# Two-layer masked graph attention over graph pairs with split fp16 matmuls

A Trainium2 kernel in raw Bass, and a series of changes to it. Each change is traced through the code, then its result is given.

The kernel handles two graphs per pair and runs one hand-written program for each of the sync, gpsimd, scalar, vector and tensor engines inside one `nc.Block()`. The static lists `TENSOR_PLAN` and `PLAN` interleave the first layer's masked softmax attention with the second layer's adjacency-weighted relation, over `TURNS = PAIRS + 2` turns. Outside the setup products, operands are kept as fp16 high and low halves, each product takes the three `SPLIT` terms into PSUM, and the sync queue transposes halves by DMA. At startup six weight matrices pass through the three `stage` buffers, which borrow the bytes of `rv`, `rq` and `x_res[:, 1, :, :]`. Only explicit semaphore counts order the engines and the DMA queues.

## The inputs

The reference program's inputs, by name, type and shape:

~~~text
x: float32 [64, 256, 512]
adj: float32 [256, 256]
L0_gnn_Wq: float32 [512, 512]
L0_gnn_bq: float32 [512]
L0_gnn_Wk: float32 [512, 512]
L0_gnn_bk: float32 [512]
L0_gnn_Wv: float32 [512, 512]
L0_gnn_bv: float32 [512]
L1_gnn_Wq: float32 [512, 512]
L1_gnn_Wk: float32 [512, 512]
L1_gnn_Wv: float32 [512, 512]
~~~

## The kernel

This version passes the check below.

~~~python
import concourse.bass as bass
from concourse import mybir
from contextlib import ExitStack
def adjacency_attention_two_layers(
    nc: bass.Bass,
    x: bass.AP,
    adj: bass.AP,
    wq0: bass.AP,
    bq0: bass.AP,
    wk0: bass.AP,
    bk0: bass.AP,
    wv0: bass.AP,
    bv0: bass.AP,
    wq1: bass.AP,
    wk1: bass.AP,
    wv1: bass.AP,
    out: bass.AP,
):
    fp32 = mybir.dt.float32
    fp16 = mybir.dt.float16
    ALU = mybir.AluOpType
    ACT = mybir.ActivationFunctionType
    GRAPHS, N, D = x.shape
    HEADS, HD = 8, 64
    P = 128
    PAIRS = GRAPHS // 2
    TOK = 2 * N
    TILES = TOK // P
    NT = N // P
    KT = D // P
    UNITS = 2 * HEADS
    EPS = 1e-5
    WS = 32.0
    QS = -WS * HD ** -0.5
    SCORE = -1.0 / (QS * WS * HD ** 0.5)
    MASK = 1.0e9 / SCORE
    SPLIT = ((0, 0), (0, 1), (1, 0))
    BIG = 3.0e38
    RING = 4
    SLOTS = [("q", 0, 0), ("rel", 1, 2), ("k", 0, 0), ("v", 0, 0), ("v", 1, 0), ("out", 0, 2), ("v", 2, 0),
             ("v", 3, 0), ("out", 1, 2), ("q", 1, 0), ("out", 2, 2), ("k", 1, 0), ("out", 3, 2), ("q", 2, 0),
             ("k", 2, 0), ("rv", 0, 1), ("rv", 1, 1), ("q", 3, 0), ("rv", 2, 1), ("rv", 3, 1), ("rq", 0, 1),
             ("rq", 1, 1), ("rq", 2, 1), ("rq", 3, 1), ("k", 3, 0), ("rel", 0, 1)]
    PERIOD = len(SLOTS)
    SCORED = [5, 8, 13, 16, 19, 22, 26, 28]
    MULTIPLIED = [9, 10, 12, 13, 17, 18, 20, 21, 23, 24, 26, 27, 29, 30, 31, 32]
    BESIDE = {1: [("squares", 0, 2), ("rel_scale", 0, 2)],
              2: [("residual", 2, 1), ("rel_split", 0, 2)],
              4: [("squares", 1, 2), ("rel_scale", 1, 2)],
              5: [("rel_split", 1, 2)],
              8: [("residual", 3, 1)],
              9: [("ln1_stats", 0, 1), ("ln1_stats", 1, 1)],
              10: [("ln1_stats", 2, 1), ("ln1_stats", 3, 1), ("ln1_power", 0, 1)],
              12: [("ln1_scale", 0, 1), ("ln1_apply", 0, 1), ("ln1_split", 0, 1), ("ln1_apply", 1, 1),
                   ("ln1_split", 1, 1), ("ln1_apply", 2, 1), ("ln1_split", 2, 1), ("ln1_apply", 3, 1),
                   ("ln1_split", 3, 1), ("ln0_stats", 0, -1), ("ln0_stats", 1, -1)],
              13: [("ln0_stats", 2, -1), ("ln0_stats", 3, -1), ("ln0_power", 0, -1)],
              16: [("ln0_scale", 0, -1)],
              17: [("residual", 0, 0)],
              18: [("ln0_apply", 0, -1), ("ln0_split", 0, -1), ("ln0_apply", 1, -1), ("ln0_split", 1, -1)],
              21: [("ln0_apply", 2, -1), ("ln0_split", 2, -1)],
              23: [("residual", 1, 0)],
              24: [("ln0_apply", 3, -1), ("ln0_split", 3, -1)]}
    LOADS = {13: [("x_res", 0, 0), ("x_res", 1, 0)], 14: [("x_res", 2, 0), ("x_res", 3, 0)],
             1: [("x_in", 0, -1), ("x_in", 1, -1)], 2: [("x_in", 2, -1), ("x_in", 3, -1)]}
    def on(at, steps):
        return [(kind, n, slot // PERIOD) for slot, kind, n in steps if slot % PERIOD == at]
    FIRST, SECOND = [(slot, 2 * j) for j, slot in enumerate(SCORED)], [(slot + 1, 2 * j + 1) for j, slot in enumerate(SCORED)]
    BY_UNIT = sorted(FIRST + SECOND)
    ENDED = [slot + 1 for slot in SCORED[1::2]]
    def tensor_slot(at):
        return (on(at, [(slot, "scores", n) for slot, n in FIRST]) + [SLOTS[at]]
                + on(at, [(slot, "pv", n) for n, slot in enumerate(MULTIPLIED)]))
    def other_slot(at):
        steps = on(at, [(slot + 1, "norm", m) for m, slot in enumerate(MULTIPLIED[3::4])])
        kind, n, back = SLOTS[at - 1]
        before = [(kind, n, back + (at == 0))]
        if kind == "v":
            steps += before
        steps += on(at, [(slot, "mask", n) for slot, n in FIRST])
        if kind != "v":
            steps += before
        steps += on(at, [(slot - 1, "mask", n) for slot, n in SECOND])
        steps += on(at, [(slot + 1, "inverse", m) for m, slot in enumerate(ENDED)])
        steps += BESIDE.get(at, [])
        for slot, n in BY_UNIT:
            steps += on(at, [(slot, "exp", n), (slot, "split", n)])
        return steps + LOADS.get(at, [])
    TENSOR_PLAN = [step for at in range(PERIOD) for step in tensor_slot(at)]
    PLAN = [step for at in range(PERIOD) for step in other_slot(at)]
    TURNS = PAIRS + 2
    PROJECT = [(kind, n) for kind, n, _ in SLOTS if kind in ("q", "k", "v")]
    RELATE = [(kind, n) for back in (1, 2) for kind, n, b in SLOTS if b == back]
    HALVED = [st for st in RELATE if st[0] in ("rq", "rv")]
    NPC, NRC, NRH = len(PROJECT), len(RELATE), len(HALVED)
    REL_LAST = RELATE.index(("rel", 1)) + 1
    SETUP = [st for st in RELATE if st[0] in ("rq", "rv") or st == ("rel", 0)]
    NSETUP = len(SETUP)
    def unit(u):
        return u // 4, (u % 4) // 2, u % 2
    xv = x.rearrange("(n g) (t p) d -> n p (g t) d", g=2, p=P)
    ov = out.rearrange("(n g) (t p) d -> n p (g t) d", g=2, p=P)
    ctx = ExitStack()
    with ctx:
        def sb(name, shape, dt=fp32):
            return ctx.enter_context(nc.sbuf_tensor(name, shape, dt))
        def bank(name, shape):
            return ctx.enter_context(nc.psum_tensor(name, shape, fp32))
        def sem(name):
            return ctx.enter_context(nc.semaphore(name))
        wq = sb("wq", [P, 2, KT, D], fp16)
        wk = sb("wk", [P, 2, KT, D], fp16)
        wv = sb("wv", [P, 2, KT, D], fp16)
        wm = sb("wm", [P, 2, KT, D], fp16)
        wvt = sb("wvt", [P, 2, KT, D], fp16)
        bq = sb("bq", [P, KT])
        bk = sb("bk", [P, KT])
        bv = sb("bv", [P, D])
        ident = sb("ident", [P, P])
        mask = sb("mask", [P, NT, N])
        adj_t = sb("adj_t", [P, NT, N])
        half = sb("half", [P, TILES])
        x_in = sb("x_in", [P, TILES, D])
        h = sb("h", [P, 2, D])
        h_halves = sb("h_halves", [P, TILES, 2, D], fp16)
        h0t = sb("h0t", [P, 2, 2, KT, TOK], fp16)
        q_st = sb("q_st", [P, KT, 2, TOK], fp16)
        k_st = sb("k_st", [P, KT, 2, TOK], fp16)
        v_sum = sb("v_sum", [P, 2, D])
        v = sb("v", [P, 2, 2, TILES, D], fp16)
        x_res = sb("x_res", [P, 2, TILES, D])
        masked = sb("masked", [P, 2, NT, N])
        neg_max = sb("neg_max", [P, 2, NT])
        probs = sb("probs", [P, 2, NT, N])
        halves = sb("halves", [P, RING, 2, NT * N], fp16)
        row_sum = sb("row_sum", [P, 2, TILES, 2])
        row_inv = sb("row_inv", [P, 2, TILES, 2])
        probs_t = sb("probs_t", [P, RING, 2, NT, NT, P], fp16)
        attn = sb("attn", [P, 2, TILES * 2, HD])
        h1t = sb("h1t", [P, 2, KT, TOK], fp16)
        rq = sb("rq", [P, 2, KT, TOK], fp16)
        rv = sb("rv", [P, 2, TILES, D], fp16)
        rel = sb("rel", [P, 2, NT, N])
        rel_halves = sb("rel_halves", [P, 2, 2, NT * N], fp16)
        rel_t = sb("rel_t", [P, 2, 2, NT, NT, P], fp16)
        sq_sum = sb("sq_sum", [P, 2, NT])
        sq_pow = sb("sq_pow", [P, 2, NT])
        sq_work = sb("sq_work", [P, NT])
        rel_inv = sb("rel_inv", [P, 2, NT])
        result = sb("result", [P, 2, D])
        adj_in = result[:, 0, :].rearrange("p (t n) -> p t n", t=NT)
        stats = sb("stats", [P, 2, TILES, 6])
        moments = sb("moments", [P, 2, TILES, 2])
        var = sb("var", [P, 2, TILES])
        guess = sb("guess", [P, 2, TILES])
        ln_work = sb("ln_work", [P, 2, TILES])
        rstd = sb("rstd", [P, 2, TILES])
        shift = sb("shift", [P, 2, TILES])
        S = [bank(f"S{i}", [P, NT, N]) for i in range(2)]
        O = [bank(f"O{i}", [P, TILES * 2, HD]) for i in range(2)]
        PB = [bank(f"PB{i}", [P, TOK]) for i in range(2)]
        RB = [bank(f"RB{i}", [P, TOK]) for i in range(2)]
        x_loaded = [sem(f"x_loaded{t}") for t in range(TILES)]
        res_loaded = [sem(f"res_loaded{i}") for i in range(2)]
        w_loaded = [sem(f"w_loaded{i}") for i in range(6)]
        small_loaded = sem("small_loaded")
        adj_loaded = sem("adj_loaded")
        stored = [sem(f"stored{i}") for i in range(2)]
        consts_ready = sem("consts_ready")
        ident_zero = sem("ident_zero")
        w_high = sem("w_high")
        w_low = sem("w_low")
        scaled = sem("scaled")
        setup_product = sem("setup_product")
        setup_high = sem("setup_high")
        setup_done = sem("setup_done")
        p_product = sem("p_product")
        p_high = sem("p_high")
        p_done = sem("p_done")
        v_low = sem("v_low")
        scored = sem("scored")
        maxed = sem("maxed")
        exped = sem("exped")
        halved_high = sem("halved_high")
        halved_low = sem("halved_low")
        turned = [sem(f"turned{i}") for i in range(RING)]
        summed = sem("summed")
        inverted = sem("inverted")
        normed = sem("normed")
        residual = sem("residual")
        settled = sem("settled")
        r_product = sem("r_product")
        r_high = sem("r_high")
        r_done = sem("r_done")
        squared = sem("squared")
        rel_guess = sem("rel_guess")
        rel_steps = sem("rel_steps")
        rel_scale = sem("rel_scale")
        rel_high = sem("rel_high")
        rel_low = sem("rel_low")
        rel_turned = [sem(f"rel_turned{i}") for i in range(2)]
        ln_steps = [sem(f"ln_steps{i}") for i in range(2)]
        ln_var = [sem(f"ln_var{i}") for i in range(2)]
        ln_guess = [sem(f"ln_guess{i}") for i in range(2)]
        ln_scale = [sem(f"ln_scale{i}") for i in range(2)]
        ln_done = [sem(f"ln_done{i}") for i in range(2)]
        h_high = [sem(f"h_high{i}") for i in range(2)]
        h_low = [sem(f"h_low{i}") for i in range(2)]
        h_turned = [[sem(f"h_turned{i}_{t}") for t in range(TILES)] for i in range(2)]
        block = ctx.enter_context(nc.Block())
        def as_weight(buffer):
            return buffer[:, :, :, :].rearrange("p a k t -> p (a k t)").bitcast(fp32)\
                                     .rearrange("p (k t) -> p k t", k=KT)
        stage = [as_weight(rv), as_weight(rq), x_res[:, 1, :, :]]
        def need(eng, semaphore, value):
            if value > 0:
                eng.wait_ge(semaphore, value)
        def pairs(plan):
            for turn in range(TURNS):
                for kind, n, back in plan:
                    if kind in ("rv", "rq", "rel") and turn - back == -1 and (kind, n) in SETUP:
                        yield "setup_" + kind, n, turn - back
                    elif 0 <= turn - back < PAIRS:
                        yield kind, n, turn - back
        @block.sync
        def _(sp):
            def turn_h(layer, n, pair):
                sp.wait_ge(h_low[layer], TILES * pair + n + 1)
                dst = h0t[:, pair % 2] if layer == 0 else h1t
                cols = dst[:, :, :, n * P:(n + 1) * P].rearrange("p a k t -> p (a k) t")
                sp.dma_start_transpose(cols, h_halves[:, n, :, :].rearrange("p a d -> p (a d)"))\
                    .then_inc(h_turned[layer][n], 16)
            for t in range(TILES):
                sp.dma_start(x_in[:, t, :], xv[0][:, t, :]).then_inc(x_loaded[t], 16)
            for n, w in enumerate((wq0, wk0, wv0)):
                sp.dma_start(stage[n], w.rearrange("(t p) n -> p t n", p=P)).then_inc(w_loaded[n], 16)
            sp.dma_start(adj_in, adj.rearrange("(t p) n -> p t n", p=P)).then_inc(adj_loaded, 16)
            for n in range(TILES):
                turn_h(0, n, 0)
            for n, w in enumerate((wv1, wq1, wk1)):
                sp.wait_ge(w_low, n + 1)
                sp.dma_start(stage[n], w.rearrange("(t p) n -> p t n", p=P)).then_inc(w_loaded[3 + n], 16)
            for kind, n, p in pairs(PLAN):
                if kind == "x_in" and p > 0:
                    sp.wait_ge(ln_done[0], TILES * (p - 1) + n + 1)
                    sp.dma_start(x_in[:, n, :], xv[p][:, n, :]).then_inc(x_loaded[n], 16)
                elif kind == "x_res":
                    if p == 1 and n == 0:
                        sp.wait_ge(setup_done, NSETUP)
                    need(sp, r_done, NRC * (p - 2) + RELATE.index(("out", n)) + 1)
                    sp.dma_start(x_res[:, p % 2, n, :], xv[p][:, n, :]).then_inc(res_loaded[p % 2], 16)
                elif kind == "split":
                    sp.wait_ge(halved_low, UNITS * p + n + 1)
                    sp.dma_start_transpose(
                        probs_t[:, n % RING, :, :, :, :].rearrange("p h i j q -> p (h i j) q"),
                        halves[:, n % RING, :, :].rearrange("p h k -> p (h k)")).then_inc(turned[n % RING], 16)
                elif kind == "ln0_split" and p > 0:
                    need(sp, p_product, NPC * (p - 1))
                    turn_h(0, n, p)
                elif kind == "ln1_split":
                    if p > 0:
                        sp.wait_ge(r_product, NRC * (p - 1) + REL_LAST)
                    turn_h(1, n, p)
                elif kind == "rel_split":
                    sp.wait_ge(rel_low, 2 * p + n + 1)
                    need(sp, r_product, NRC * p)
                    sp.dma_start_transpose(
                        rel_t[:, n, :, :, :, :].rearrange("p h i j q -> p (h i j) q"),
                        rel_halves[:, n, :, :].rearrange("p h k -> p (h k)")).then_inc(rel_turned[n], 16)
                elif kind == "out":
                    sp.wait_ge(r_done, NRC * p + RELATE.index(("out", n)) + 1)
                    sp.dma_start(ov[p][:, n, :], result[:, n % 2, :]).then_inc(stored[n % 2], 16)
            for i in range(2):
                sp.wait_ge(stored[i], 16 * PAIRS * TILES // 2)
        @block.gpsimd
        def _(pool):
            nc.gpsimd.memset(ident[:, :], 0.0).then_inc(ident_zero, 1)
            nc.gpsimd.memset(half[:, :], -0.5).then_inc(consts_ready, 1)
            pool.wait_ge(ident_zero, 1)
            nc.gpsimd.affine_select(out=ident[:, :], in_=ident[:, :], compare_op=ALU.not_equal, fill=1.0,
                                    base=0, pattern=[[-1, P]], channel_multiplier=1).then_inc(consts_ready, 1)
            pool.wait_ge(consts_ready, 2)
            def ln_power(layer, count):
                pool.wait_ge(ln_var[layer], count)
                nc.gpsimd.tensor_tensor(guess[:, layer, :], var[:, layer, :], half[:, :],
                                        ALU.pow).then_inc(ln_guess[layer], 1)
            def h_low_half(layer, n, pair):
                pool.wait_ge(h_high[layer], TILES * pair + n + 1)
                nc.gpsimd.tensor_tensor(h_halves[:, n, 1, :], h[:, n % 2, :],
                                        h_halves[:, n, 0, :], ALU.subtract).then_inc(h_low[layer], 1)
            ln_power(0, 1)
            for n in range(TILES):
                h_low_half(0, n, 0)
            for kind, n, p in pairs(PLAN):
                if kind == "v":
                    pool.wait_ge(p_high, NPC * p + PROJECT.index((kind, n)) + 1)
                    nc.gpsimd.tensor_tensor(v[:, p % 2, 1, n, :], v_sum[:, n % 2, :], v[:, p % 2, 0, n, :],
                                            ALU.subtract).then_inc(v_low, 1)
                elif kind == "split":
                    pool.wait_ge(halved_high, UNITS * p + n + 1)
                    nc.gpsimd.tensor_tensor(halves[:, n % RING, 1, :],
                                            probs[:, n % 2, :, :].rearrange("p t n -> p (t n)"),
                                            halves[:, n % RING, 0, :], ALU.subtract).then_inc(halved_low, 1)
                elif kind == "ln0_power" and p > 0:
                    ln_power(0, p + 1)
                elif kind == "ln1_power":
                    ln_power(1, p + 1)
                elif kind == "ln0_split" and p > 0:
                    h_low_half(0, n, p)
                elif kind == "ln1_split":
                    h_low_half(1, n, p)
                elif kind == "residual":
                    if n == 0:
                        pool.wait_ge(res_loaded[p % 2], 16 * TILES * (p // 2 + 1))
                    pool.wait_ge(normed, KT * p + n + 1)
                    cols = x_res[:, p % 2, :, n * P:(n + 1) * P]
                    nc.gpsimd.tensor_tensor(cols, cols,
                                            attn[:, n % 2, :, :].rearrange("p (t e) d -> p t (e d)", e=2),
                                            ALU.add).then_inc(residual, 1)
                elif kind == "rel_scale":
                    pool.wait_ge(squared, 2 * p + n + 1)
                    nc.gpsimd.tensor_tensor(sq_pow[:, n, :], sq_sum[:, n, :], half[:, 0:NT],
                                            ALU.pow).then_inc(rel_guess, 1)
        @block.scalar
        def _(act):
            act.dma_start(bq[:, :], bq0.rearrange("(m p) -> p m", p=P),
                          allow_slow_non_contiguous=True).then_inc(small_loaded, 16)
            act.dma_start(bk[:, :], bk0.rearrange("(m p) -> p m", p=P),
                          allow_slow_non_contiguous=True).then_inc(small_loaded, 16)
            act.dma_start(bv[:, :], bv0.partition_broadcast(P)).then_inc(small_loaded, 16)
            def ln_apply(layer, src, n, pair, before, count):
                act.wait_ge(ln_scale[layer], pair + 1)
                if n >= 2:
                    act.wait_ge(h_low[layer], TILES * pair + n - 1)
                else:
                    need(act, before, count)
                nc.scalar.activation(h[:, n % 2, :], src[:, n, :], ACT.Relu, scale=rstd[:, layer, n:n + 1],
                                     bias=shift[:, layer, n:n + 1]).then_inc(ln_done[layer], 1)
            def h_high_half(layer, n, pair, before, count):
                act.wait_ge(ln_done[layer], TILES * pair + n + 1)
                need(act, before, count)
                nc.scalar.activation(h_halves[:, n, 0, :], h[:, n % 2, :],
                                     ACT.Copy).then_inc(h_high[layer], 1)
            def weight_high(n, w, scale):
                act.wait_ge(w_loaded[n], 16)
                nc.scalar.activation(w[:, 0, :, :], stage[n], ACT.Copy, scale=scale).then_inc(w_high, 1)
            for n in range(2):
                ln_apply(0, x_in, n, 0, h_low[0], 0)
            for n in range(2):
                h_high_half(0, n, 0, h_turned[0][n], 0)
            weight_high(0, wq, QS)
            for n in range(2, 4):
                ln_apply(0, x_in, n, 0, h_low[0], 0)
            for n in range(2, 4):
                h_high_half(0, n, 0, h_turned[0][n], 0)
            weight_high(1, wk, WS)
            weight_high(2, wv, WS)
            act.wait_ge(scaled, 1)
            def setup_high_half(step):
                kind, n = step
                c = SETUP.index(step)
                if kind != "rel":
                    act.wait_ge(setup_product, c + 1)
                    dst = (wm if kind == "rq" else wvt)[:, 0, n, :]
                    nc.scalar.activation(dst, RB[c % 2][:, :], ACT.Copy, scale=WS).then_inc(setup_high, 1)
            for kind, n, p in pairs(PLAN):
                if kind in ("q", "k"):
                    c = PROJECT.index((kind, n))
                    act.wait_ge(p_product, NPC * p + c + 1)
                    if p > 0:
                        act.wait_ge(scored, UNITS * (p - 1) + 4 * n + 4)
                    dst, b = (q_st, bq) if kind == "q" else (k_st, bk)
                    nc.scalar.activation(dst[:, n, 0, :], PB[c % 2][:, :], ACT.Identity,
                                         bias=b[:, n:n + 1]).then_inc(p_high, 1)
                elif kind == "v":
                    need(act, summed, UNITS * (p - 1))
                    act.wait_ge(p_done, NPC * p + PROJECT.index((kind, n)) + 1)
                    nc.scalar.activation(v[:, p % 2, 0, n, :], v_sum[:, n % 2, :], ACT.Copy).then_inc(p_high, 1)
                elif kind == "exp":
                    m, g, e = unit(n)
                    act.wait_ge(maxed, UNITS * p + n + 1)
                    need(act, halved_low, UNITS * p + n - 1)
                    if n % 4 == 0:
                        need(act, inverted, KT * p + m - 1)
                    for i in range(NT):
                        ins = nc.scalar.activation(probs[:, n % 2, i, :], masked[:, n % 2, i, :], ACT.Exp,
                                                   bias=neg_max[:, n % 2, i:i + 1], scale=-1.0,
                                                   accum_out=row_sum[:, m % 2, g * NT + i, e:e + 1])
                    ins.then_inc(exped, 1)
                elif kind == "split":
                    act.wait_ge(exped, UNITS * p + n + 1)
                    need(act, summed, UNITS * p + n - RING + 1)
                    nc.scalar.activation(halves[:, n % RING, 0, :],
                                         probs[:, n % 2, :, :].rearrange("p t n -> p (t n)"),
                                         ACT.Copy).then_inc(halved_high, 1)
                elif kind in ("setup_rq", "setup_rv", "setup_rel"):
                    setup_high_half((kind[6:], n))
                elif kind in ("rq", "rv"):
                    c = RELATE.index((kind, n))
                    act.wait_ge(r_product, NRC * p + c + 1)
                    dst = (rq if kind == "rq" else rv)[:, 0, n, :]
                    nc.scalar.activation(dst, RB[c % 2][:, :], ACT.Copy).then_inc(r_high, 1)
                elif kind == "squares":
                    act.wait_ge(r_done, NRC * p + RELATE.index(("rel", n)) + 1)
                    need(act, rel_turned[n], 16 * p)
                    dump = rel_halves[:, n, :, :].rearrange("p a k -> p (a k)").bitcast(fp32)
                    for i in range(NT):
                        ins = nc.scalar.activation(dump[:, i * N:(i + 1) * N], rel[:, n, i, :], ACT.Square,
                                                   accum_out=sq_sum[:, n, i:i + 1])
                    ins.then_inc(squared, 1)
                elif kind == "rel_split":
                    act.wait_ge(rel_scale, 2 * p + n + 1)
                    act.wait_ge(squared, 2 * p + n + 1)
                    for i in range(NT):
                        ins = nc.scalar.activation(rel_halves[:, n, 0, i * N:(i + 1) * N], rel[:, n, i, :],
                                                   ACT.Copy, scale=rel_inv[:, n, i:i + 1])
                    ins.then_inc(rel_high, 1)
                elif kind == "ln0_apply" and p > 0:
                    ln_apply(0, x_in, n, p, h_low[p > 1], TILES * max(p - 2, 0) + n + 3)
                elif kind == "ln0_split" and p > 0:
                    h_high_half(0, n, p, h_turned[p > 1][n], 16 * max(p - 1, 1))
                elif kind == "ln1_apply":
                    ln_apply(1, x_res[:, p % 2, :, :], n, p, h_low[0], TILES * min(p + 1, PAIRS - 1) + n + 3)
                elif kind == "ln1_split":
                    h_high_half(1, n, p, h_turned[0][n], 16 * min(p + 2, PAIRS))
        @block.vector
        def _(dve):
            def settle():
                dve.sem_inc(settled, 1)
            def refine(value, y, work, result_, done, steps, base):
                nc.vector.tensor_tensor(work, y, value, ALU.mult).then_inc(steps, 1)
                dve.wait_ge(steps, base + 1)
                nc.vector.tensor_tensor(work, work, y, ALU.mult).then_inc(steps, 1)
                dve.wait_ge(steps, base + 2)
                nc.vector.tensor_scalar(work, work, -0.5, 1.5, ALU.mult, ALU.add).then_inc(steps, 1)
                dve.wait_ge(steps, base + 3)
                nc.vector.tensor_tensor(result_, y, work, ALU.mult).then_inc(done, 1)
            LN_STEPS = 6
            def ln_stats(layer, src, t, count):
                base = LN_STEPS * (count - 1)
                ins = nc.vector.bn_stats(stats[:, layer, t, :], src[:, t, :])
                if t < TILES - 1:
                    return
                ins.then_inc(ln_steps[layer], 1)
                dve.wait_ge(ln_steps[layer], base + 1)
                settle()
                for t in range(TILES):
                    ins = nc.vector.bn_aggr(moments[:, layer, t, :], stats[:, layer, t, :])
                ins.then_inc(ln_steps[layer], 1)
                dve.wait_ge(ln_steps[layer], base + 2)
                nc.vector.tensor_scalar(var[:, layer, :], moments[:, layer, :, 1], EPS, None,
                                        ALU.add).then_inc(ln_var[layer], 1)
            def ln_scales(layer, count):
                base = LN_STEPS * (count - 1)
                dve.wait_ge(ln_guess[layer], count)
                refine(var[:, layer, :], guess[:, layer, :], ln_work[:, layer, :], rstd[:, layer, :],
                       ln_steps[layer], ln_steps[layer], base + 2)
                dve.wait_ge(ln_steps[layer], base + LN_STEPS)
                nc.vector.scalar_tensor_tensor(shift[:, layer, :], moments[:, layer, :, 0], -1.0,
                                               rstd[:, layer, :], ALU.mult, ALU.mult).then_inc(ln_scale[layer], 1)
            for t in range(TILES):
                dve.wait_ge(x_loaded[t], 16)
                ln_stats(0, x_in, t, 1)
            ln_scales(0, 1)
            for n, (w, scale) in enumerate(((wq, QS), (wk, WS), (wv, WS))):
                dve.wait_ge(w_high, n + 1)
                nc.vector.scalar_tensor_tensor(w[:, 1, :, :].rearrange("p t n -> p (t n)"),
                                               stage[n].rearrange("p t n -> p (t n)"), scale,
                                               w[:, 0, :, :].rearrange("p t n -> p (t n)"),
                                               ALU.mult, ALU.subtract).then_inc(w_low, 1)
            dve.wait_ge(small_loaded, 48)
            for b, scale in ((bq, QS), (bk, WS), (bv, WS)):
                ins = nc.vector.tensor_scalar(b[:, :], b[:, :], scale, None, ALU.mult)
            dve.wait_ge(adj_loaded, 16)
            nc.vector.tensor_scalar(mask[:, :, :], adj_in, 0.0, MASK,
                                    ALU.is_equal, ALU.mult).then_inc(scaled, 1)
            dve.wait_ge(scaled, 1)
            def setup_low_half(step):
                kind, n = step
                c = SETUP.index(step)
                if kind == "rel":
                    dve.wait_ge(setup_product, c + 1)
                    nc.vector.tensor_copy(adj_t[:, :, :].rearrange("p t n -> p (t n)"),
                                          RB[c % 2][:, :]).then_inc(setup_done, 1)
                else:
                    dve.wait_ge(setup_high, c + 1 - (c > SETUP.index(("rel", 0))))
                    w = wm if kind == "rq" else wvt
                    nc.vector.scalar_tensor_tensor(w[:, 1, n, :], RB[c % 2][:, :], WS, w[:, 0, n, :],
                                                   ALU.mult, ALU.subtract).then_inc(setup_done, 1)
            for kind, n, p in pairs(PLAN):
                if kind in ("q", "k"):
                    c = PROJECT.index((kind, n))
                    dve.wait_ge(p_high, NPC * p + c + 1)
                    dst, b = (q_st, bq) if kind == "q" else (k_st, bk)
                    nc.vector.scalar_tensor_tensor(dst[:, n, 1, :], PB[c % 2][:, :], b[:, n:n + 1],
                                                   dst[:, n, 0, :], ALU.add, ALU.subtract).then_inc(p_done, 1)
                elif kind == "v":
                    c = PROJECT.index((kind, n))
                    dve.wait_ge(p_product, NPC * p + c + 1)
                    need(dve, v_low, TILES * p + n - 1)
                    nc.vector.tensor_tensor(v_sum[:, n % 2, :], PB[c % 2][:, :], bv[:, :],
                                            ALU.add).then_inc(p_done, 1)
                elif kind == "mask":
                    dve.wait_ge(scored, UNITS * p + n - n % 2 + 2)
                    need(dve, exped, UNITS * p + n - 1)
                    settle()
                    for i in range(NT):
                        ins = nc.vector.tensor_tensor_reduce(
                            out=masked[:, n % 2, i, :], in0=S[n % 2][:, i, :], in1=mask[:, i, :],
                            scale=SCORE, scalar=BIG, op0=ALU.add, op1=ALU.min,
                            accum_out=neg_max[:, n % 2, i:i + 1])
                    ins.then_inc(maxed, 1)
                elif kind == "inverse":
                    dve.wait_ge(exped, UNITS * p + 4 * n + 4)
                    nc.vector.reciprocal(row_inv[:, n % 2, :, :], row_sum[:, n % 2, :, :]).then_inc(inverted, 1)
                elif kind == "norm":
                    dve.wait_ge(summed, UNITS * p + 4 * n + 4)
                    dve.wait_ge(inverted, KT * p + n + 1)
                    need(dve, residual, KT * p + n - 1)
                    inv = row_inv[:, n % 2, :, :].rearrange("p t e -> p (t e)")
                    nc.vector.scalar_tensor_tensor(attn[:, n % 2, :, :], O[n % 2][:, :, :], 1.0 / WS,
                                                   inv.unsqueeze(2).broadcast_to([P, TILES * 2, HD]),
                                                   ALU.mult, ALU.mult).then_inc(normed, 1)
                elif kind in ("setup_rq", "setup_rv", "setup_rel"):
                    setup_low_half((kind[6:], n))
                elif kind in ("rq", "rv"):
                    c = RELATE.index((kind, n))
                    dve.wait_ge(r_high, NRH * p + HALVED.index((kind, n)) + 1)
                    dst = rq if kind == "rq" else rv
                    nc.vector.tensor_tensor(dst[:, 1, n, :], RB[c % 2][:, :], dst[:, 0, n, :],
                                            ALU.subtract).then_inc(r_done, 1)
                elif kind == "rel":
                    c = RELATE.index((kind, n))
                    dve.wait_ge(r_product, NRC * p + c + 1)
                    need(dve, rel_low, 2 * (p - 1) + n + 1)
                    nc.vector.tensor_tensor(rel[:, n, :, :], RB[c % 2][:, :].rearrange("p (t n) -> p t n", t=NT),
                                            adj_t[:, :, :], ALU.mult).then_inc(r_done, 1)
                elif kind == "rel_split":
                    dve.wait_ge(rel_high, 2 * p + n + 1)
                    for i in range(NT):
                        cols = slice(i * N, (i + 1) * N)
                        ins = nc.vector.scalar_tensor_tensor(rel_halves[:, n, 1, cols], rel[:, n, i, :],
                                                             rel_inv[:, n, i:i + 1], rel_halves[:, n, 0, cols],
                                                             ALU.mult, ALU.subtract)
                    ins.then_inc(rel_low, 1)
                elif kind == "out":
                    c = RELATE.index((kind, n))
                    dve.wait_ge(r_product, NRC * p + c + 1)
                    need(dve, stored[n % 2], 16 * (2 * p + n // 2))
                    nc.vector.scalar_tensor_tensor(result[:, n % 2, :], RB[c % 2][:, :], 1.0 / WS,
                                                   x_res[:, p % 2, n, :], ALU.mult, ALU.add).then_inc(r_done, 1)
                elif kind == "rel_scale":
                    dve.wait_ge(rel_guess, 2 * p + n + 1)
                    refine(sq_sum[:, n, :], sq_pow[:, n, :], sq_work[:, :], rel_inv[:, n, :], rel_scale,
                           rel_steps, 6 * p + 3 * n)
                elif kind == "ln0_stats" and p > 0:
                    dve.wait_ge(x_loaded[n], 16 * (p + 1))
                    ln_stats(0, x_in, n, p + 1)
                elif kind == "ln0_scale" and p > 0:
                    ln_scales(0, p + 1)
                elif kind == "ln1_stats":
                    if n == 0:
                        dve.wait_ge(residual, KT * (p + 1))
                    ln_stats(1, x_res[:, p % 2, :, :], n, p + 1)
                elif kind == "ln1_scale":
                    ln_scales(1, p + 1)
        @block.tensor
        def _(pe):
            def product(dst, left, right, pairs):
                for n, (i, j) in enumerate(pairs):
                    ins = nc.tensor.matmul(dst, left(i), right(j), start=(n == 0), stop=(n == len(pairs) - 1))
                return ins
            over_features = [((h1_, k), (h2_, k)) for k in range(KT) for h1_, h2_ in SPLIT]
            def col(n, size=P):
                return slice(n * size, (n + 1) * size)
            pe.wait_ge(consts_ready, 2)
            def setup_chunk(step):
                kind, n = step
                c = SETUP.index(step)
                dst = RB[c % 2]
                need(pe, setup_done, c - 1)
                if kind == "rq":
                    if n == 0:
                        pe.wait_ge(w_loaded[4], 16)
                        pe.wait_ge(w_loaded[5], 16)
                    for k in range(KT):
                        ins = nc.tensor.matmul(dst[:, :], stage[1][:, k, col(n)], stage[2][:, k, :],
                                               start=(k == 0), stop=(k == KT - 1))
                elif kind == "rv":
                    if n == 0:
                        pe.wait_ge(w_loaded[3], 16)
                    for k in range(KT):
                        ins = nc.tensor.transpose(dst[:, col(k)], stage[0][:, k, col(n)], ident[:, :])
                else:
                    pe.wait_ge(adj_loaded, 16)
                    for i in range(NT):
                        for j in range(NT):
                            ins = nc.tensor.transpose(dst[:, i * N + j * P:i * N + (j + 1) * P],
                                                      adj_in[:, j, col(i)], ident[:, :])
                ins.then_inc(setup_product, 1)
            for kind, n, p in pairs(TENSOR_PLAN):
                if kind in ("q", "k", "v"):
                    c = PROJECT.index((kind, n))
                    dst = PB[c % 2]
                    need(pe, p_done, NPC * p + c - 1)
                    if kind == "v":
                        if p == 0 and n == 0:
                            pe.wait_ge(w_low, 3)
                        ins = product(dst[:, :], lambda i: h0t[:, p % 2, i[0], i[1], col(n)],
                                      lambda j: wv[:, j[0], j[1], :], over_features)
                    else:
                        if p == 0 and n == 0:
                            pe.wait_ge(w_low, 1 if kind == "q" else 2)
                        if (kind, n) == PROJECT[0]:
                            for t in range(TILES):
                                pe.wait_ge(h_turned[0][t], 16 * (p + 1))
                        w = wq if kind == "q" else wk
                        ins = product(dst[:, :], lambda i: w[:, i[0], i[1], col(n)],
                                      lambda j: h0t[:, p % 2, j[0], j[1], :], over_features)
                    ins.then_inc(p_product, 1)
                elif kind == "scores":
                    m, g, _ = unit(n)
                    if n % 4 == 0:
                        pe.wait_ge(p_done, NPC * p + PROJECT.index(("k", m)) + 1)
                    need(pe, maxed, UNITS * p + n)
                    for i in range(NT):
                        for t, (hq, hk) in enumerate(SPLIT):
                            for e in range(2):
                                own = col(e, HD)
                                ins = nc.tensor.matmul(S[e][:, i, :], q_st[own, m, hq, col(g * NT + i)],
                                                       k_st[own, m, hk, col(g, N)], start=(t == 0),
                                                       stop=(t == len(SPLIT) - 1))
                    ins.then_inc(scored, 2)
                elif kind == "pv":
                    m, g, e = unit(n)
                    if n in (0, 2):
                        pe.wait_ge(v_low, TILES * p + n + 2)
                    if n % 4 == 0:
                        need(pe, normed, KT * p + m - 1)
                    pe.wait_ge(turned[n % RING], 16 * (p * UNITS // RING + n // RING + 1))
                    for i in range(NT):
                        ins = product(O[m % 2][:, (g * NT + i) * 2 + e, :],
                                      lambda k: probs_t[:, n % RING, k[0], i, k[1], :],
                                      lambda k: v[:, p % 2, k[0], g * NT + k[1], col(2 * m + e, HD)],
                                      [((h1_, j), (h2_, j)) for j in range(NT) for h1_, h2_ in SPLIT])
                    ins.then_inc(summed, 1)
                elif kind in ("setup_rq", "setup_rv", "setup_rel"):
                    setup_chunk((kind[6:], n))
                elif kind in ("rq", "rv", "rel", "out"):
                    c = RELATE.index((kind, n))
                    dst = RB[c % 2]
                    if p == 0 and c == 0:
                        pe.wait_ge(setup_done, NSETUP)
                    need(pe, r_done, NRC * p + c - 1)
                    if kind == "rq":
                        ins = product(dst[:, :], lambda i: wm[:, i[0], i[1], col(n)],
                                      lambda j: h1t[:, j[0], j[1], :], over_features)
                    elif kind == "rv":
                        pe.wait_ge(h_turned[1][n], 16 * (p + 1))
                        ins = product(dst[:, :], lambda i: h1t[:, i[0], i[1], col(n)],
                                      lambda j: wvt[:, j[0], j[1], :], over_features)
                    elif kind == "rel":
                        if n == 0:
                            pe.wait_ge(r_done, NRC * p + RELATE.index(("rq", KT - 1)) + 1)
                        for i in range(NT):
                            ins = product(dst[:, col(i, N)], lambda k: rq[:, k[0], k[1], col(n * NT + i)],
                                          lambda k: h1t[:, k[0], k[1], col(n, N)], over_features)
                    else:
                        g, i = n // NT, n % NT
                        if i == 0:
                            pe.wait_ge(rel_turned[g], 16 * (p + 1))
                            pe.wait_ge(r_done, NRC * p + RELATE.index(("rv", g * NT + NT - 1)) + 1)
                        ins = product(dst[:, :], lambda k: rel_t[:, g, k[0], i, k[1], :],
                                      lambda k: rv[:, k[0], g * NT + k[1], :],
                                      [((h1_, j), (h2_, j)) for j in range(NT) for h1_, h2_ in SPLIT])
                    ins.then_inc(r_product, 1)
_INS = ['x', 'adj', 'L0_gnn_Wq', 'L0_gnn_bq', 'L0_gnn_Wk', 'L0_gnn_bk', 'L0_gnn_Wv', 'L0_gnn_bv',
        'L1_gnn_Wq', 'L1_gnn_Wk', 'L1_gnn_Wv']
def kernel(**inputs):
    import numpy as _np
    import concourse.bacc as _bacc
    from concourse import mybir as _mybir
    from concourse.bass_utils import run_bass_kernel_spmd as _run
    nc = _bacc.Bacc("TRN2", target_bir_lowering=False, num_devices=1)
    arrays, args = {}, []
    for name in _INS:
        a = _np.ascontiguousarray(inputs[name])
        arrays[f"in_{name}_dram"] = a
        args.append(nc.dram_tensor(f"in_{name}_dram", a.shape, _mybir.dt.from_np(a.dtype), kind="ExternalInput").ap())
    shape = inputs['x'].shape
    args.append(nc.dram_tensor("out_0_dram", shape, _mybir.dt.float32, kind="ExternalOutput").ap())
    adjacency_attention_two_layers(nc, *args)
    r = _run(nc, [arrays], core_ids=[0])
    return r.results[0]["out_0_dram"]
~~~

## The check

Each version is built for the chip and then run in the instruction-level simulator with its race detector on. The run must end, and the outputs must be finite and agree with the reference within bounds. A version can fail by a data race (a PSUM bank conflict among them), a semaphore race, a deadlock, NaN or inf, wrong values, a read of memory that it has not written, or a refusal by the build. The simulator fills memory that was never written with NaN and refuses most reads of bytes that still belong to an earlier tile.

## Change 1, to the kernel above

~~~diff
--- before.py
+++ after.py
@@ -65,7 +65,8 @@
              1: [("x_in", 0, -1), ("x_in", 1, -1)], 2: [("x_in", 2, -1), ("x_in", 3, -1)]}
     def on(at, steps):
         return [(kind, n, slot // PERIOD) for slot, kind, n in steps if slot % PERIOD == at]
-    FIRST, SECOND = [(slot, 2 * j) for j, slot in enumerate(SCORED)], [(slot + 1, 2 * j + 1) for j, slot in enumerate(SCORED)]
+    FIRST = [(slot, 2 * j) for j, slot in enumerate(SCORED)]
+    SECOND = [(slot + 1, 2 * j + 1) for j, slot in enumerate(SCORED)]
     BY_UNIT = sorted(FIRST + SECOND)
     ENDED = [slot + 1 for slot in SCORED[1::2]]
     def tensor_slot(at):
@@ -232,8 +233,7 @@
                     .then_inc(h_turned[layer][n], 16)
             for t in range(TILES):
                 sp.dma_start(x_in[:, t, :], xv[0][:, t, :]).then_inc(x_loaded[t], 16)
-            for n, w in enumerate((wq0, wk0, wv0)):
-                sp.dma_start(stage[n], w.rearrange("(t p) n -> p t n", p=P)).then_inc(w_loaded[n], 16)
+            sp.dma_start(stage[0], wq0.rearrange("(t p) n -> p t n", p=P)).then_inc(w_loaded[0], 16)
             sp.dma_start(adj_in, adj.rearrange("(t p) n -> p t n", p=P)).then_inc(adj_loaded, 16)
             for n in range(TILES):
                 turn_h(0, n, 0)
@@ -348,11 +348,13 @@
                 ln_apply(0, x_in, n, 0, h_low[0], 0)
             for n in range(2):
                 h_high_half(0, n, 0, h_turned[0][n], 0)
+            act.dma_start(stage[1], wk0.rearrange("(t p) n -> p t n", p=P)).then_inc(w_loaded[1], 16)
             weight_high(0, wq, QS)
             for n in range(2, 4):
                 ln_apply(0, x_in, n, 0, h_low[0], 0)
             for n in range(2, 4):
                 h_high_half(0, n, 0, h_turned[0][n], 0)
+            act.dma_start(stage[2], wv0.rearrange("(t p) n -> p t n", p=P)).then_inc(w_loaded[2], 16)
             weight_high(1, wk, WS)
             weight_high(2, wv, WS)
             act.wait_ge(scaled, 1)
~~~

The loads of `wk0` into `stage[1]` and `wv0` into `stage[2]` move from the sync queue to the scalar queue, between startup activations, and the `FIRST`/`SECOND` assignment becomes two statements. Two things are to be checked: whether `weight_high` reads `stage[1]` and `stage[2]` only after `w_loaded[1]` and `w_loaded[2]` show each load complete, and whether the later sync reloads of those buffers stay ordered behind these loads through `w_low`.

After the diff, one DMA on the scalar queue writes `wk0` into `stage[1]`, ahead of `weight_high(0, wq, QS)`, and one writes `wv0` into `stage[2]`, ahead of `weight_high(1, wk, WS)`. Each is the only incrementer of its semaphore, by 16. `weight_high` opens with `act.wait_ge(w_loaded[n], 16)`, and the Trainium skill's page "DMA: Bandwidth & Descriptors" states that the full 16 means all data has landed. Both reads are covered. The scalar waits ahead of the two issues are on `ln_scale[0]`, `ln_done[0]`, `h_low[0]` and `w_loaded[0]`; none needs either load, so no wait circles back.

The sync reloads follow `sp.wait_ge(w_low, n + 1)`: 2 before `wq1` enters `stage[1]`, 3 before `wk1` enters `stage[2]`. Those `w_low` counts come from vector instructions that read `stage[n]` after `dve.wait_ge(w_high, n + 1)`, and `w_high` 2 and 3 come from the activations behind the `w_loaded` waits. The chain runs load, high half, low half, reload across both queues. The reloads count on `w_loaded[4]` and `w_loaded[5]`. `FIRST` and `SECOND` keep the same expressions.

Verdict: it passes the check.

Result: the version passed the check.

## Change 2, to the kernel above

~~~diff
--- before.py
+++ after.py
@@ -353,6 +353,7 @@
                 ln_apply(0, x_in, n, 0, h_low[0], 0)
             for n in range(2, 4):
                 h_high_half(0, n, 0, h_turned[0][n], 0)
+            act.dma_start(stage[2], wv0.rearrange("(t p) n -> p t n", p=P)).then_inc(w_loaded[2], 16)
             weight_high(1, wk, WS)
             weight_high(2, wv, WS)
             act.wait_ge(scaled, 1)
~~~

A load of `wv0` into `stage[2]`, incrementing `w_loaded[2]` by 16, is issued from the scalar queue before `weight_high(1, wk, WS)`, and the sync queue's loads stay as they are. Two things are to be checked: whether all writes to `stage[2]` are ordered against one another, and whether the wait for 16 on `w_loaded[2]` in `weight_high` covers every write in flight to the bytes it reads.

`stage[2]` is `x_res[:, 1, :, :]`. The sync loop over `(wq0, wk0, wv0)` already writes `wv0` there with `.then_inc(w_loaded[n], 16)` at n = 2, and the new scalar DMA writes the same bytes. Before issuing it, the scalar program has waited on `ln_scale[0]`, `ln_done[0]`, `h_low[0]` and, in `weight_high(0, wq, QS)`, on `w_loaded[0]`. Those counts come from the `x_in` and `wq0` loads and the startup normalisation; none depends on `w_loaded[2]`. The Trainium skill's page "DMA: Bandwidth & Descriptors" says that the ordering a kernel author has between two DMAs is a waited completion semaphore. The second write to `x_res` therefore starts with the first still free to be in flight: a data race between the two queues.

The count is a second fault. `w_loaded[2]` now receives 32, while `weight_high(2, wv, WS)` waits for 16, which the same eight engines of each load can supply with the other partitions still missing. Equal source bytes do not repair that on a chip. The write conflict is met first, because it stands once the scalar DMA is issued, ahead of `weight_high(2, wv, WS)`.

Verdict: it fails with a data race.

Result: the version failed with a data race.

~~~text
RaceCondition: Single-core race (core 0)
WRITE(x_res) without proper synchronization with prior op WRITE(x_res) that updates w_loaded2 to 16, but this WRITE only waited on w_loaded2 >= 0. Both are SDMA packets (numbered per (queue, engine) ring, over the whole run, in the order their producers registered them): prior is packets on HWDGE queue of SP (qSPDynamicHW) engines 0,1,2,3,4,5,6,7,8,9,10,11,12,13,14,15 (#6 on engine 0); current is packets on HWDGE queue of Activation (qActDynamicHW) engines 0,1,2,3,4,5,6,7,8,9,10,11,12,13,14,15 (#3 on engine 0): different DMA queues, and nothing but a waited semaphore orders packets across queu [cut]
[cut]
~~~

## Change 3, to the kernel above

~~~diff
--- before.py
+++ after.py
@@ -348,6 +348,7 @@
                 ln_apply(0, x_in, n, 0, h_low[0], 0)
             for n in range(2):
                 h_high_half(0, n, 0, h_turned[0][n], 0)
+            act.dma_start(stage[1], wk0.rearrange("(t p) n -> p t n", p=P)).then_inc(w_loaded[1], 16)
             weight_high(0, wq, QS)
             for n in range(2, 4):
                 ln_apply(0, x_in, n, 0, h_low[0], 0)
~~~

A load of `wk0` into `stage[1]`, incrementing `w_loaded[1]` by 16, is issued from the scalar queue before `weight_high(0, wq, QS)`, and the sync queue's loads stay as they are. Two things are to be checked: whether all writes to `stage[1]` are ordered against one another, and whether the wait for 16 on `w_loaded[1]` in `weight_high` covers every write in flight to the bytes it reads.

`stage[1]` is `as_weight(rq)`, and two DMAs now fill it with `wk0`: the sync loop's step n = 1 and the new scalar one, each adding 16 to `w_loaded[1]`. Ahead of the new line the scalar program runs `ln_apply` and `h_high_half` for n = 0 and 1. Their waits are `ln_scale[0]` at 1 and `ln_done[0]` at 1 and 2; the `need` calls carry a count of 0 and emit nothing. No `w_loaded` semaphore has been waited on by then, and the normalisation behind those counts uses no load but those of `x_in`. The two writes to `rq` sit on different queues with no wait between them, so they race.

`weight_high(1, wk, WS)` waits for 16 of the 32 increments that `w_loaded[1]` now gets. The Trainium skill's page "DMA: Bandwidth & Descriptors" warns that two DMAs in flight on one semaphore can fill such a count before either has fully landed, so this read is uncovered too, and a chip could read missing weights. That wait comes after `weight_high(0, wq, QS)`; the conflicting write to `rq` is issued before it, so the write race is met first.

Verdict: it fails with a data race.

Result: the version failed with a data race.

~~~text
RaceCondition: Single-core race (core 0)
WRITE(rq) without proper synchronization with prior op WRITE(rq) that updates w_loaded1 to 16, but this WRITE only waited on w_loaded1 >= 0. Both are SDMA packets (numbered per (queue, engine) ring, over the whole run, in the order their producers registered them): prior is packets on HWDGE queue of SP (qSPDynamicHW) engines 0,1,2,3,4,5,6,7,8,9,10,11,12,13,14,15 (#5 on engine 0); current is packets on HWDGE queue of Activation (qActDynamicHW) engines 0,1,2,3,4,5,6,7,8,9,10,11,12,13,14,15 (#3 on engine 0): different DMA queues, and nothing but a waited semaphore orders packets across queues. Re [cut]
[cut]
~~~
